# A change to a kernel

A Trainium2 kernel in raw Bass. Each change is traced through the code before it is run; then its result is given, and at the end why.

## The inputs

The reference program's inputs, by name, type and shape:

~~~text
L0_attn_a_x: float32 [8, 512, 256]
L0_attn_a_w_qkv: float32 [256, 768]
L0_attn_a_w_out: float32 [256, 256]
L0_attn_a_pos_bias: float32 [44, 16]
L0_attn_a_scale_embed: float32 [44, 16]
L0_attn_a_if_gain: float32 [16]
L0_attn_b_Wq: float32 [256, 256]
L0_attn_b_bq: float32 [256]
L0_attn_b_Wk: float32 [256, 256]
L0_attn_b_bk: float32 [256]
L0_attn_b_Wv: float32 [256, 256]
L0_attn_b_bv: float32 [256]
L0_attn_b_Wo: float32 [256, 256]
L0_attn_b_bo: float32 [256]
L0_ffn_enc_W: float32 [256, 512]
L0_ffn_enc_b: float32 [512]
L0_ffn_s2c_W: float32 [512, 64]
L0_ffn_s2c_b: float32 [64]
L0_ffn_rW1: float32 [64, 64]
L0_ffn_rb1: float32 [64]
L0_ffn_rW2: float32 [64, 8]
L0_ffn_rb2: float32 [8]
L0_ffn_We1: float32 [8, 64, 256]
L0_ffn_be1: float32 [8, 256]
L0_ffn_We2: float32 [8, 256, 64]
L0_ffn_be2: float32 [8, 64]
L0_ffn_c2s_W: float32 [64, 512]
L0_ffn_c2s_b: float32 [512]
L0_ffn_dec_W: float32 [512, 256]
L0_ffn_dec_b: float32 [256]
L0_ffn_ln_g: float32 [256]
L0_ffn_ln_b: float32 [256]
~~~

## The kernel

This version passes the check below. Parts that the changes do not touch are left out, as marked.

~~~python
import concourse.bass as bass
from concourse import mybir
from concourse.alu_op_type import AluOpType as ALU
from contextlib import ExitStack
from collections import namedtuple
import numpy as np
P = 128
NB, T, D = 8, 512, 256
TT = T // P
KD = D // P
H, HD = 16, 16
HS = 32
HPT = P // HD
NEAR = 41
SLOTS = [NEAR - 1 - s for s in range(NEAR)] + [96, 128, 384]
REF_OF = [NEAR - 1 - s for s in range(NEAR)] + [42, 41, 43]
J = len(SLOTS)
GROUP_J = [16, 16, 12]
NG = len(GROUP_J)
PAD = 384
BW = P + NEAR - 1
FF, M, E, EH = 512, 64, 8, 256
KF = FF // P
NEG = -1.0e30
EPS = 1e-5
PACK_A = [("ident", P), ("pos_bias", 2 * NG), ("w_qkv", KD * 3 * D), ("w_out_a", KD * D), ("gain", KD)]
PACK_B = [
# ... lines 28 to 32 left out
PACK_S = [("pair_sel", (E // 2) * P), ("slot_mask", 4 * HS), ("se", J), ("is_slot", NG * P), ("ahead", T), ("causal", P),
          ("causal_T", P), ("we1", E * EH)]
def columns(names):
    at, n = {}, 0
    for name, w in names:
        at[name] = (n, n + w)
        n += w
    return at, n
AT, KEPT_W = columns(PACK_A + PACK_B)
AT_S, SETUP_W = columns(PACK_S)
A_W = sum(w for _, w in PACK_A)
S_W = SETUP_W - E * EH
Call = namedtuple("Call", "stage i a b f batch")
IN_PAIR = {"A": 2, "B": 2, "F": 4}
SHARED = {"A": "AB", "B": "AB", "F": "F"}
NORM_PHASES = ["stats", "pow", "xn", "turn"]
TILES = [
# ... lines 50 to 54 left out
OUTPUTS = [("on", 0), ("on", 1), ("oNT", 0), ("pr", 0), ("on", 2), ("oNT", 1), ("pr", 1), ("on", 3), ("oNT", 2),
           ("pr", 2), ("oNT", 3), ("pr", 3)]
EXPERTS = [
# ... lines 58 to 61 left out
PHASES = {
# ... lines 63 to 68 left out
WEIGHTS = {
# ... lines 70 to 86 left out
SPAN = {"A": (0, 1), "B": (0, 1), "F": (0.056, 0.916)}
def merged(stages):
    order = []
    for s in stages:
        weights = WEIGHTS["F beside " + stages[0] if s == "F" else s]
        total, done = sum(weights), 0
        for name, w in zip(PHASES[s], weights, strict=True):
            done += w
            first, span = SPAN[s]
            order.append((first + span * done / total, s, name))
    return [(s, name) for _, s, name in sorted(order, key=lambda x: x[0])]
def together(**programs):
    ahead = {s: next(p, None) for s, p in programs.items()}
    for s, name in merged(list(programs)):
        if ahead[s] == name:
            ahead[s] = next(programs[s], None)
    assert not any(ahead.values()), ahead
BANKS = {"A": ([0, 1, 2, 3], [4]), "B": ([0, 1, 2, 3], [4]), "F": ([5, 6, 7], [])}
SHARE = [[(0,), (1,), (2,), (3,)], [(0,), (1,), (2,), (3,)], [(0, 1), (2, 3)], [(0, 1, 2, 3)]]
QUADS = H // 4
STEPS = [(g, k) for g in range(QUADS) for k in range(TT)]
MAX_FILLS = [[(3, 0)], [(2, 0), (0, 3 * P)], [(1, 0)]]
def plan():
    order = {"A": [("xnT", 0), ("xnT", 1)], "B": [("xnT", 0), ("xnT", 1)], "F": [("xnT", 0), ("xnT", 1)]}
    qkv = [("qk", m) for m in range(4)] + [("v", n) for n in range(2)]
    a = order["A"]
    a.extend(qkv + [("sT", g) for g in range(2 * NG)])
    for kind, i in TILES:
        if kind == "tS":
            a.extend([("tS", i, 0), ("tS", i, 1)])
        elif kind == "keys":
            a.extend([("pA", i, q) for q in range(4)] + [("pB", i, q) for q in range(2) if i > 0])
        elif kind != "p":
            a.append((kind, i))
    b = order["B"]
    b.extend(qkv)
    for h in range(H):
        b.extend([("S", h, n) for n in range(len(MAX_FILLS))])
        if h == HPT + 1:
            b.append(("mT", 0))
    b.append(("mT", 1))
    for n in range(len(STEPS) + 1):
        if n < len(STEPS):
            b.extend([("ST", *STEPS[n], m) for m in range(len(SHARE[STEPS[n][1]]))])
        if n > 0 and STEPS[n - 1][1] == 0:
            b.append(("oT", STEPS[n - 1][0]))
    b.extend(OUTPUTS)
    f = order["F"]
    f.extend([("enc", m) for m in range(KF)] + ["cont", "rh", "lg"] + EXPERTS)
    f.extend([("c2s", m) for m in range(KF)] + [("dec", n) for n in range(TT // 2)])
    fills, uses = {}, {}
    for s, names in order.items():
        turn, used, fills[s] = [0, 0], [0] * 8, {}
        for name in names:
            held = int(name[0] == "oT")
            bank = BANKS[s][held][turn[held] % len(BANKS[s][held])]
            turn[held] += 1
            fills[s][name] = (bank, used[bank])
            used[bank] += 1
        uses[s] = used
    return fills, uses
FILLS, USES = plan()
PRODUCTS = [(hf, g, col, r) for hf in range(2) for g in range(NG) for r in range(4) for col in range(GROUP_J[g] // 4)]
FIRST = [hf * J + 16 * g for hf in range(2) for g in range(NG)]
LAST = [n - 1 for n in FIRST[1:]] + [2 * J - 1]
def slot(n):
    _, g, col, r = PRODUCTS[n]
    return 16 * g + 4 * col + r
ATTN_SETUP = 11
DVE_SETUP = 25
PARITY = ("_even", "_odd")
NORM = {"var": 1, "rstd": 1, "xn_ready": TT}
SIGNALS = {
    "A": {
        **NORM, "x_loaded": 16, "vs_shifted": 64, "prod_made": 2 * J,
        "prod_used": 2 * J - len(LAST), "pa_ready": TT,
        "band_written_even": 16 * TT // 2, "band_written_odd": 16 * TT // 2,
        "band_read_even": 16 * TT // 2, "band_read_odd": 16 * TT // 2, "far_ready": TT, "oN_ready": TT,
        "dve_step": 22, "pool_step": 8,
    },
    "B": {
        **NORM, "hi_ready": 4, "r1_ready": 4, "mid_ready": 4, "lo_ready": 4,
        "split_written": 16 * 3, "stack_read": 16 * 13, "maxima_ready": 2,
        "maxima_written_even": 16, "maxima_written_odd": 16, "maxima_read_even": 16, "maxima_read_odd": 16,
        "pv_done": 12, "dve_step": 16,
    },
    "F": {
        **NORM, "var_2": 1, "rstd_2": 1, "lgd_ready": 1, "gexp_ready": 1, "gates_ready": 1, "dect_ready": TT,
        "moe_ready": 1, "cont_lo_ready": 1, "x_ready": 1, "dve_step": 21,
    },
}
def build(nc, x_dram, kept_dram, setup_dram, out_dram):
    fp32, bf16, fp32r = mybir.dt.float32, mybir.dt.bfloat16, mybir.dt.float32r
    ACT = mybir.ActivationFunctionType
    AX = mybir.AxisListType.X
    band_dram = nc.dram_tensor("band", (TT, P * (BW + 1) * H), fp32, kind="Internal").ap()
    maxima_dram = nc.dram_tensor("maxima", (2, 3, HPT, T), bf16, kind="Internal").ap()
    split_dram = nc.dram_tensor("splits", (3, 4 * P, T), bf16, kind="Internal").ap()
    ctx = ExitStack()
    with ctx:
        def sb(name, shape, dt=fp32):
            return ctx.enter_context(nc.sbuf_tensor(name, shape, dt))
        kept = sb("kept", [P, KEPT_W])
        x_in = sb("x_in", [P, TT, D])
# ... lines 191 to 198 left out
        V = sb("V", [P, TT, H, HS])
# ... lines 200 to 204 left out
        q_bias = sb("q_bias", [P, KD])
# ... lines 206 to 216 left out
        ARENA = {"AB": 15300, "F": 8890}
        arena = {k: sb("arena_" + k, [P, n]) for k, n in ARENA.items()}
        taken = {}
        def part(n, of="AB", at=None):
            a = taken.get(of, 0) if at is None else at
            taken[of] = a + n
            assert taken[of] <= ARENA[of], taken[of]
            return arena[of][:, a:a + n]
# ... lines 225 to 228 left out
        RD = 9
# ... lines 230 to 236 left out
        v_near = part((TT - 1) * H * HS).rearrange("p (i h d) -> p i h d", i=TT - 1, h=H)
        far = part(2 * D).rearrange("p (r h d) -> p r h d", r=2, h=H)
        far_t = part(D).rearrange("p (h d) -> p h d", h=H)
        mx = part(TT * H).rearrange("p (i h) -> p i h", i=TT)
        far_den = part(2 * H).rearrange("p (r h) -> p r h", r=2)
        qk32 = part(4 * T, at=0).rearrange("p (m t) -> p m t", m=4)
        split = part(4 * 3 * T // 2).bitcast(bf16).rearrange("p (m s t) -> p m s t", m=4, s=3)
        RS = 2
        p_T = part(RS * 4 * T, at=0).rearrange("p (r c q) -> p r c q", r=RS, c=4)
        oT_all = part(QUADS * T).rearrange("p (g t) -> p g t", g=QUADS)
        q_st = part(H * T // 2).bitcast(bf16).rearrange("p (h t) -> p h t", h=H)
        k_st = part(H * T // 2).bitcast(bf16).rearrange("p (h t) -> p h t", h=H)
        neg_max = part(TT * H).rearrange("p (h i) -> p h i", h=H)
# ... lines 250 to 254 left out
        RH = 8
# ... lines 256 to 281 left out
        def c(name, a=0, n=None):
            lo, hi = AT[name]
            return kept[:, lo + a:hi if n is None else lo + a + n]
        def c3(name, k):
            return c(name).rearrange("p (k n) -> p k n", k=k)
        def s_only(name):
            lo, hi = AT_S[name]
            return setup_only[:, lo:hi]
        ident = c("ident")
        w_qkv, w_out = c3("w_qkv", KD), c3("w_out_a", KD)
        wq, wk, wv, wo = (c3(n, KD) for n in ("wq", "wk", "wv", "wo"))
        enc_w, s2c_w, dec_w = c3("enc_w", KD), c3("s2c_w", KF), c3("dec_w", KF)
        we2 = c("we2").rearrange("p (e k m) -> p e k m", e=E, k=2)
        bank = [ctx.enter_context(nc.psum_tensor(f"bank{i}", [P, T], fp32)) for i in range(8)]
        full = [ctx.enter_context(nc.semaphore(f"bank{i}_full")) for i in range(8)]
        free = [ctx.enter_context(nc.semaphore(f"bank{i}_read")) for i in range(8)]
        sem = {s: {n: ctx.enter_context(nc.semaphore(f"{s}_{n}")) for n in names} for s, names in SIGNALS.items()}
        y_stored = [ctx.enter_context(nc.semaphore("y_stored" + x)) for x in PARITY]
        pack_a_loaded, pack_b_loaded, pack_s_loaded, setup_dve, setup_pool, setup_pe, setup_band = (
            ctx.enter_context(nc.semaphore(n)) for n in ("pack_a_loaded", "pack_b_loaded", "pack_s_loaded", "setup_dve",
                                                         "setup_pool", "setup_pe", "setup_band"))
        SETTLED = (pack_a_loaded, 16)
        def calls_before(u, s):
            return IN_PAIR[s], {"A": u.a, "B": u.b, "F": u.f}[s]
        def nth(u, name, k):
            per, (in_pair, ahead_) = SIGNALS[u.stage][name], calls_before(u, u.stage)
            return sem[u.stage][name], u.i * (in_pair * per) + (ahead_ * per + k)
        def fills_before(u, name):
            n, before = FILLS[u.stage][name]
            counts = [(calls_before(u, s), USES[s][n]) for s in SHARED[u.stage]]
            return n, sum(k * w for (k, _), w in counts), before + sum(a * w for (_, a), w in counts)
        def place(u, name, of=free):
            n, _ = FILLS[u.stage][name]
            return bank[n], of[n]
        def bank_full(u, name):
            n, per_pair, before = fills_before(u, name)
            return full[n], u.i * per_pair + (before + 1)
        def bank_read(u, name):
            n, per_pair, before = fills_before(u, name)
            return free[n], u.i * per_pair + (before + 2)
        def bank_free(u, name):
            n, per_pair, before = fills_before(u, name)
            return free[n], u.i * per_pair + (before + 1)
        def latest(u, names):
            fills = FILLS[u.stage]
            last = {fills[name][0]: name for name in sorted(names, key=lambda x: fills[x][1])}
            return list(last.values())
        def covered(u, name, others):
            return [x for x in latest(u, others) if FILLS[u.stage][x][0] != FILLS[u.stage][name][0]]
        def product_used(u, n):
            if n in LAST:
                return bank_full(u, ("sT", LAST.index(n)))
            return nth(u, "prod_used", sum(k not in LAST for k in range(n + 1)))
        def step_done(u, n):
            g, k = STEPS[n]
            return bank_full(u, ("oT", g)) if k == TT - 1 else nth(u, "pv_done", 3 * g + k + 1)
        def rows_of(dram, u):
            b = u.i * 2 + u.batch
            part_ = dram[b:b + 1] if isinstance(u.i, int) else dram[bass.ds(b, 1), :, :]
            return part_.rearrange("o (i p) n -> p (o i) n", p=P)
        PAIRS = NB // 2
        FIRST_A = Call("A", 0, 0, 0, 0, 0)
        def pair(i):
            return [(Call("A", i, 1, 0, 0, 1), Call("F", i, 0, 0, 0, 0)),
                    (Call("B", i, 2, 0, 0, 0), Call("F", i, 0, 0, 1, 1)),
                    (Call("B", i, 2, 1, 0, 1), Call("F", i, 0, 0, 2, 0)),
                    (Call("A", i, 2, 2, 0, 2), Call("F", i, 0, 0, 3, 1))]
        def rounds(engine, local, causal_, experts):
            def one(attn, moe_call):
                if attn.stage == "A":
                    together(A=local(attn), F=experts(moe_call))
                else:
                    together(B=causal_(attn), F=experts(moe_call))
# ... lines 355 to 365 left out
        def _(sp):
            def load_x(u, batch):
                sp.dma_start(x_in[:], rows_of(x_dram, u._replace(batch=batch))).then_inc(sem["A"]["x_loaded"], 16)
# ... lines 369 to 379 left out
            def local_attention(u):
                sp.wait_ge(*SETTLED)
                sp.wait_ge(*bank_read(u, ("v", 1)))
                vs_shifted = sem["A"]["vs_shifted"]
                sp.dma_start(v_96[0:96, 1:TT], V[32:P, 0:TT - 1]).then_inc(vs_shifted, 16)
# ... lines 385 to 388 left out
                for k, written in ((0, True), (1, True), (0, False), (1, False), (2, True), (2, False), (3, True),
                                   (3, False)):
                    sp.wait_ge(*SETTLED)
                    if written:
                        sp.wait_ge(*nth(u, "pa_ready", k + 1))
# ... lines 394 to 401 left out
                if not (isinstance(u.i, int) and 2 * u.i + u.batch == NB - 1):
                    sp.wait_ge(*SETTLED)
                    sp.wait_ge(*bank_read(u, ("pr", TT - 1)))
                    load_x(u, u.batch + 1)
            def causal_attention(u):
                for s in range(3):
                    sp.wait_ge(*SETTLED)
                    sp.wait_ge(*nth(u, ("hi_ready", "mid_ready", "lo_ready")[s], 4))
                    sp.dma_start(split_dram[s].rearrange("(m p) t -> p m t", p=P), split[:, :, s, :]
                                 ).then_inc(sem["B"]["split_written"], 16)
                sp.wait_ge(*SETTLED)
                sp.wait_ge(*nth(u, "split_written", 16 * 3))
                for slot_, parts in enumerate([(0, 0), (0, 1), (1, 0), (1, 1), (0, 2), (2, 0)]):
                    for half, st in enumerate([q_st, k_st]):
                        src = split_dram[parts[half], half * KD * P:(half + 1) * KD * P]
                        sp.dma_start(st[slot_ * HD:(slot_ + 1) * HD, :, :], src.rearrange("(h d) t -> d h t", d=HD)
                                     ).then_inc(sem["B"]["stack_read"], 16)
                sp.dma_start(k_st[6 * HD:6 * HD + 3, :, :].rearrange("p h (n t) -> p (h n) t", t=P),
                             ones_b[0:3, :].unsqueeze(1).broadcast_to([3, H * TT, P])
                             ).then_inc(sem["B"]["stack_read"], 16)
                for hf in range(2):
                    sp.wait_ge(*SETTLED)
                    sp.wait_ge(*bank_read(u, ("mT", hf)))
                    sp.dma_start(maxima_dram[hf].rearrange("s h t -> (s h) t"), max_T[0:3 * HPT, hf, :]
                                 ).then_inc(sem["B"]["maxima_written" + PARITY[hf]], 16)
                    sp.wait_ge(*SETTLED)
                    sp.wait_ge(*nth(u, "maxima_written" + PARITY[hf], 16))
                    sp.dma_start(q_st[6 * HD:6 * HD + 3, hf * HPT:(hf + 1) * HPT, :], maxima_dram[hf]
                                 ).then_inc(sem["B"]["maxima_read" + PARITY[hf]], 16)
            def store_y(u):
                sp.wait_ge(*SETTLED)
                sp.wait_ge(*nth(u, "x_ready", 1))
                sp.dma_start(rows_of(out_dram, u), x_of[u.batch][:]).then_inc(y_stored[u.batch], 16)
            def one(attn, moe_call):
                (local_attention if attn.stage == "A" else causal_attention)(attn)
                if moe_call.f >= 2:
                    store_y(moe_call)
# ... lines 439 to 450 left out
        def _(pool):
# ... lines 452 to 455 left out
            pool.wait_ge(setup_pool, 4)
            nc.gpsimd.memset(V[:, :, :, HD:HD + 1], 1.0).then_inc(setup_pool, 1)
            pool.wait_ge(setup_pool, 5)
            def power(u, norm, which=""):
                pool.wait_ge(*nth(u, "var" + which, 1))
                nc.gpsimd.tensor_tensor(norm.rstd[:], norm.var[:], minus_half[:], ALU.pow
                                        ).then_inc(sem[u.stage]["rstd" + which], 1)
            def local_attention(u):
                step = [0]
                def link(ins):
                    step[0] += 1
                    ins.then_inc(sem["A"]["pool_step"], 1)
                    pool.wait_ge(*nth(u, "pool_step", step[0]))
# ... lines 469 to 478 left out
                    def p_of(s):
                        return p_nat[:, i % 2, s, :].unsqueeze(2).broadcast_to([P, H, HD])
# ... lines 481 to 494 left out
            def causal_attention(u):
                yield "pow"
                power(u, norms["AB"])
            def experts(u):
                yield "pow"
                power(u, norms["F"])
                yield "pow_2"
                power(u, norms["F"], "_2")
# ... lines 503 to 506 left out
        def _(act):
            act.wait_ge(setup_dve, ATTN_SETUP)
            def read_xnT(u, norm):
                for k in range(KD):
                    act.wait_ge(*bank_full(u, ("xnT", k)))
                    ps, read = place(u, ("xnT", k))
                    nc.scalar.copy(norm.xnT[:, k, :], ps[:]).then_inc(read, 1)
            def read_oNT(u, i):
                act.wait_ge(*bank_full(u, ("oNT", i)))
                ps, read = place(u, ("oNT", i))
                nc.scalar.copy(oNT[:, i % 2, :, :], ps[:, 0:KD * P].rearrange("p (k t) -> p k t", k=KD)
                               ).then_inc(read, 1)
            def local_attention(u):
# ... lines 520 to 532 left out
                for g in range(2 * NG):
# ... lines 534 to 537 left out
                    nc.scalar.activation(sT[0:rows, g, :], ps[0:rows, :], ACT.Identity,
                                         bias=c("pos_bias", g, 1)[0:rows, :]).then_inc(read, 1)
                for kind, i in TILES:
                    if kind not in ("p", "keys", "oT", "oNT"):
                        continue
                    yield (kind, i)
                    if kind == "p":
                        act.wait_ge(*bank_read(u, ("tS", i, 0)))
                        act.wait_ge(*bank_read(u, ("tS", i, 1)))
                        nc.scalar.activation(p_nat[:, i % 2], p_nat[:, i % 2], ACT.Exp
                                             ).then_inc(sem["A"]["pa_ready"], 1)
# ... lines 549 to 554 left out
                    elif kind == "oT":
                        act.wait_ge(*bank_full(u, ("oT", i)))
                        ps, read = place(u, ("oT", i))
                        nc.scalar.copy(oTs[:, i % 2, :], ps[:]).then_inc(read, 1)
                    else:
                        read_oNT(u, i)
            def causal_attention(u):
                yield "turn"
                read_xnT(u, norms["AB"])
                yield "qkv"
                for m in range(4):
                    act.wait_ge(*bank_full(u, ("qk", m)))
                    ps, read = place(u, ("qk", m))
                    if m < KD:
                        nc.scalar.activation(qk32[:, m, :], ps[:], ACT.Identity, bias=q_bias[:, m:m + 1],
                                             scale=HD ** -0.5).then_inc(read, 1)
                    else:
                        nc.scalar.activation(qk32[:, m, :], ps[:], ACT.Identity, bias=c("bk", m - KD, 1)
                                             ).then_inc(read, 1)
                    act.wait_ge(*bank_read(u, ("qk", m)))
                    nc.scalar.copy(split[:, m, 0, :], qk32[:, m, :]).then_inc(sem["B"]["hi_ready"], 1)
                yield "split"
                for m in range(4):
                    act.wait_ge(*nth(u, "r1_ready", m + 1))
                    nc.scalar.copy(split[:, m, 1, :], qk32[:, m, :]).then_inc(sem["B"]["mid_ready"], 1)
                for hf in range(2):
                    yield ("max", HPT // 2) if hf == 0 else "maxT"
                    act.wait_ge(*bank_full(u, ("mT", hf)))
                    ps, read = place(u, ("mT", hf))
                    nc.scalar.copy(max_T[0:3 * HPT, hf, :], ps[0:3 * HPT, 0:T // 2].bitcast(bf16)).then_inc(read, 1)
                for n in range(len(STEPS) + 1):
                    yield ("step", n)
# ... lines 587 to 597 left out
                    if n > 0 and STEPS[n - 1][1] == TT - 1:
                        g = STEPS[n - 1][0]
                        act.wait_ge(*bank_full(u, ("oT", g)))
                        ps, read = place(u, ("oT", g))
                        nc.scalar.copy(oT_all[:, g, :], ps[:]).then_inc(read, 1)
                for i in range(TT):
                    yield ("oNT", i)
# ... lines 605 to 663 left out
        def _(dve):
            setup = [0]
            def once(ins):
                setup[0] += 1
                ins.then_inc(setup_dve, 1)
                dve.wait_ge(setup_dve, setup[0])
# ... lines 670 to 693 left out
            def link(u, ins):
                step[u.stage] += 1
                ins.then_inc(sem[u.stage]["dve_step"], 1)
                dve.wait_ge(*nth(u, "dve_step", step[u.stage]))
            def counted(u):
                assert step[u.stage] == SIGNALS[u.stage]["dve_step"], (u.stage, step)
# ... lines 700 to 716 left out
            def layer_norm(u, src, norm):
                yield from moments(u, src, norm, EPS)
                for i in range(TT):
                    nc.vector.tensor_scalar(norm.xn[:, i, :], src[:, i, :], norm.mv[:, i, 0:1], norm.rstd[:, i:i + 1],
                                            ALU.subtract, ALU.mult).then_inc(sem[u.stage]["xn_ready"], 1)
# ... lines 722 to 738 left out
            def normalise_local(u, i):
                dve.wait_ge(*bank_full(u, ("on", i)))
                ps, read = place(u, ("on", i))
                o = ps[:].rearrange("p (h d) -> p h d", h=H)
                link(u, nc.vector.tensor_tensor(den[:, i % 2, :], o[:, :, HD], far_den[:, i % 2], ALU.add))
                link(u, nc.vector.reciprocal(den[:, i % 2, :], den[:, i % 2, :]))
                dve.wait_ge(*nth(u, "far_ready", i + 1))
                on = oN[:, i % 2, :].rearrange("p (h d) -> p h d", h=H)
                nc.vector.tensor_tensor(on, o[:, :, 0:HD], far[:, i % 2], ALU.add).then_inc(read, 1)
                dve.wait_ge(*bank_read(u, ("on", i)))
                nc.vector.tensor_tensor(on, on, den[:, i % 2, :].unsqueeze(2).broadcast_to([P, H, HD]), ALU.mult
                                        ).then_inc(sem["A"]["oN_ready"], 1)
            def local_attention(u):
                step["A"] = 0
                yield from layer_norm(u, x_in, norms["AB"])
                for n in range(2 * J):
# ... lines 755 to 762 left out
                    nc.vector.tensor_tensor(prod[:, n % RD, :], qT[:, hf, :], kT[:, hf, at:at + T],
                                            ALU.mult).then_inc(sem["A"]["prod_made"], 1)
                for kind, i in TILES:
                    if kind not in ("tS", "keys", "on", "pr"):
# ... lines 767 to 782 left out
                    else:
# ... lines 784 to 787 left out
                        nc.vector.tensor_tensor(x_of[u.batch % 2][:, i, :], ps[:, 0:D], x_in[:, i, :], ALU.add
                                                ).then_inc(read, 1)
                dve.wait_ge(*bank_read(u, ("pr", TT - 1)))
                counted(u)
            def causal_attention(u):
                step["B"] = 0
                x_ = x_of[u.batch]
                yield from layer_norm(u, x_, norms["AB"])
                yield "qkv"
                for n in range(2):
                    dve.wait_ge(*bank_full(u, ("v", n)))
                    ps, read = place(u, ("v", n))
                    for i in range(2):
                        ins = nc.vector.tensor_tensor(
                            V[:, 2 * n + i, :, 0:HD], ps[:, i * D:(i + 1) * D].rearrange("p (h d) -> p h d", h=H),
                            c("bv").rearrange("p (h d) -> p h d", h=H), ALU.add)
                    ins.then_inc(read, 1)
                yield "split"
                for m in range(4):
                    dve.wait_ge(*nth(u, "hi_ready", m + 1))
                    nc.vector.tensor_tensor(qk32[:, m, :], qk32[:, m, :], split[:, m, 0, :], ALU.subtract
                                            ).then_inc(sem["B"]["r1_ready"], 1)
                for m in range(4):
                    dve.wait_ge(*nth(u, "mid_ready", m + 1))
                    nc.vector.tensor_tensor(split[:, m, 2, :], qk32[:, m, :], split[:, m, 1, :], ALU.subtract
                                            ).then_inc(sem["B"]["lo_ready"], 1)
                for h in range(H):
                    if h % 2 == 0:
                        yield ("max", h // 2)
                    for n, tiles in enumerate(MAX_FILLS):
                        dve.wait_ge(*bank_full(u, ("S", h, n)))
                        ps, read = place(u, ("S", h, n))
# ... lines 820 to 823 left out
                    if h % HPT == HPT - 1:
# ... lines 825 to 827 left out
                        for x in latest(u, [("S", h, n) for n in range(len(MAX_FILLS))]):
                            dve.wait_ge(*bank_read(u, x))
                        link(u, nc.vector.tensor_copy(max_parts[:, hf, :, 0, :], nm))
                        link(u, nc.vector.tensor_tensor(rest, nm, max_parts[:, hf, :, 0, :], ALU.subtract))
                        link(u, nc.vector.tensor_copy(max_parts[:, hf, :, 1, :], rest))
                        nc.vector.tensor_tensor(max_parts[:, hf, :, 2, :], rest, max_parts[:, hf, :, 1, :],
                                                ALU.subtract).then_inc(sem["B"]["maxima_ready"], 1)
                for kind, i in OUTPUTS:
                    if kind == "on":
# ... lines 837 to 842 left out
                        nc.vector.tensor_tensor(on, o[:, :, 0:HD], den[:, i % 2, :].unsqueeze(2).broadcast_to([P, H, HD]),
                                                ALU.mult).then_inc(read, 1)
                    elif kind == "pr":
                        yield (kind, i)
                        dve.wait_ge(*bank_full(u, ("pr", i)))
                        ps, read = place(u, ("pr", i))
                        nc.vector.tensor_tensor(x_[:, i, :], ps[:, 0:D], x_[:, i, :], ALU.add).then_inc(read, 1)
                        dve.wait_ge(*bank_read(u, ("pr", i)))
                        link(u, nc.vector.tensor_tensor(x_[:, i, :], x_[:, i, :], c("bo"), ALU.add))
                counted(u)
            def experts(u):
# ... lines 854 to 892 left out
                for p in range(E // 2):
# ... lines 894 to 900 left out
                    if p > 0:
                        dve.wait_ge(*bank_read(u, ("eo", p)))
                        ins = nc.vector.tensor_tensor(moe[:], moe[:], moe_t[:], ALU.add)
                        if p == E // 2 - 1:
# ... lines 905 to 931 left out
                once(nc.vector.memset(t[:], 0.0))
            once(nc.vector.memset(rh[M:M + 1, :], 1.0))
            dve.wait_ge(pack_b_loaded, 32)
            once(nc.vector.tensor_scalar(half_enc_b[:], c("enc_b"), 0.5, None, ALU.mult))
            once(nc.vector.tensor_scalar(half_c2s_b[:], c("c2s_b"), 0.5, None, ALU.mult))
            once(nc.vector.tensor_scalar(q_bias[:], c("bq"), HD ** -0.5, None, ALU.mult))
            once(nc.vector.tensor_scalar(c("s2c_w"), c("s2c_w"), 0.5, None, ALU.mult))
            once(nc.vector.tensor_scalar(c("dec_w"), c("dec_w"), 0.5, None, ALU.mult))
            we1_flat, rounded = we1[:].rearrange("p e n -> p (e n)"), arena["F"][:, SETUP_W:SETUP_W + E * EH]
            once(nc.vector.tensor_copy(rounded.bitcast(fp32r), s_only("we1")))
            once(nc.vector.tensor_copy(we1_flat[0:M, :], s_only("we1")[0:M, :]))
            once(nc.vector.tensor_tensor(we1_flat[M:P, :], s_only("we1")[M:P, :], rounded[M:P, :], ALU.subtract))
            dve.wait_ge(setup_pe, 2)
# ... lines 945 to 949 left out
        def _(pe):
            pe.wait_ge(setup_dve, ATTN_SETUP)
            pe.wait_ge(setup_pool, 5)
            def product(u, name, out, pairs, read=()):
                for x in covered(u, name, read):
                    pe.wait_ge(*bank_read(u, x))
                pe.wait_ge(*bank_free(u, name))
                ps, full_ = place(u, name, full)
                for n, (w, x) in enumerate(pairs):
                    ins = nc.tensor.matmul(out(ps), w, x, start=n == 0, stop=n == len(pairs) - 1)
                ins.then_inc(full_, 1)
            def turn_xn(u, norm):
                pe.wait_ge(*nth(u, "xn_ready", TT))
                for k in range(KD):
                    pe.wait_ge(*bank_free(u, ("xnT", k)))
                    ps, full_ = place(u, ("xnT", k), full)
                    for i in range(TT):
                        ins = nc.tensor.transpose(ps[:, i * P:(i + 1) * P], norm.xn[:, i, k * P:(k + 1) * P], ident)
                    ins.then_inc(full_, 1)
            def xnT_read(u):
                for x in latest(u, [("xnT", k) for k in range(KD)]):
                    pe.wait_ge(*bank_read(u, x))
            def queries_keys_values(u, w_of, v_of):
                xnT_read(u)
# ... lines 974 to 1006 left out
            def turn_scores(u, i):
                for hf in range(2):
                    for x in covered(u, ("tS", i, hf), [("sT", hf * NG + g) for g in range(NG)]):
                        pe.wait_ge(*bank_read(u, x))
                    pe.wait_ge(*bank_free(u, ("tS", i, hf)))
                    ps, full_ = place(u, ("tS", i, hf), full)
                    for g in range(NG):
                        rows = GROUP_J[g] * HPT
                        ins = nc.tensor.transpose(ps[:, g * P:g * P + rows], sT[0:rows, hf * NG + g, i * P:(i + 1) * P],
                                                  ident[0:rows, 0:rows])
                    ins.then_inc(full_, 1)
            def local_attention(u):
# ... lines 1019 to 1037 left out
                for kind, i in TILES:
# ... lines 1039 to 1062 left out
                    elif kind == "oT":
                        for x in covered(u, ("oT", i), [("pA", i, q) for q in range(4)]
                                         + [("pB", i, q) for q in range(2 if i > 0 else 0)]):
                            pe.wait_ge(*bank_read(u, x))
                        pe.wait_ge(*bank_free(u, ("oT", i)))
                        ps, full_ = place(u, ("oT", i), full)
# ... lines 1069 to 1080 left out
            def turn_maxima(u, hf):
                pe.wait_ge(*nth(u, "maxima_ready", hf + 1))
                pe.wait_ge(*bank_free(u, ("mT", hf)))
                ps, full_ = place(u, ("mT", hf), full)
                nc.tensor.matmul(ps[:, 0:P], ident_b[:], causal[:], start=True, stop=True)
                for i in range(TT):
                    ins = nc.tensor.transpose(ps[0:3 * HPT, i * P // 2:(i + 1) * P // 2].bitcast(bf16),
                                              max_parts[:, hf, i, :, :].rearrange("p s h -> p (s h)"), ident_b[:])
                ins.then_inc(full_, 1)
            def causal_attention(u):
# ... lines 1091 to 1093 left out
                queries_keys_values(u, lambda m, k: (wq, wk)[m // KD][:, k, (m % KD) * P:(m % KD + 1) * P],
                                    lambda k: wv[:, k, :])
                K = 6 * HD
                for h in range(H):
                    if h % 2 == 0:
                        yield ("max", h // 2)
                    if h == 0:
                        pe.wait_ge(*nth(u, "stack_read", 16 * 13))
                    for n, tiles in enumerate(MAX_FILLS):
                        pe.wait_ge(*bank_free(u, ("S", h, n)))
                        ps, full_ = place(u, ("S", h, n), full)
                        for i, at in tiles:
                            nc.tensor.matmul(ps[:, at:at + (i + 1) * P], q_st[0:K, h, i * P:(i + 1) * P],
                                             k_st[0:K, h, 0:(i + 1) * P], start=True, stop=False,
# ... lines 1108 to 1115 left out
                for n in range(len(STEPS) + 1):
                    yield ("step", n)
                    if n == 0:
                        for x in latest(u, [("v", 0), ("v", 1)]):
                            pe.wait_ge(*bank_read(u, x))
                    if n < len(STEPS):
                        g, k = STEPS[n]
                        w = T - k * P
                        if k == 0 and g % 2 == 0:
                            pe.wait_ge(*nth(u, "maxima_read" + PARITY[g // 2], 16))
                        for m, cols in enumerate(SHARE[k]):
                            pe.wait_ge(*bank_free(u, ("ST", g, k, m)))
                            ps, full_ = place(u, ("ST", g, k, m), full)
                            for at, col in enumerate(cols):
                                h = 4 * g + col
# ... lines 1131 to 1136 left out
                    if n > 0:
                        g, k = STEPS[n - 1]
                        w = T - k * P
                        for x in latest(u, [("ST", g, k, m) for m in range(len(SHARE[k]))]):
                            pe.wait_ge(*bank_read(u, x))
                        if k == 0:
                            pe.wait_ge(*bank_free(u, ("oT", g)))
                            ps_o, full_o = place(u, ("oT", g), full)
                        for col in range(4):
                            ins = nc.tensor.matmul(ps_o[HS * col:HS * (col + 1), k * P:T], V[:, k, 4 * g + col, :],
                                                   p_T[:, (n - 1) % RS, col, 0:w], start=k == 0, stop=k == TT - 1,
                                                   skip_group_check=True)
                        ins.then_inc(full_o if k == TT - 1 else sem["B"]["pv_done"], 1)
                for kind, i in OUTPUTS:
                    yield (kind, i)
# ... lines 1152 to 1229 left out
            ins.then_inc(setup_pe, 1)
            pe.wait_ge(setup_dve, DVE_SETUP)
            rounds(pe, local_attention, causal_attention, experts)
def lay_out(a):
    def rows(w, k):
        return w.reshape(k, P, -1).transpose(1, 0, 2).reshape(P, -1)
    def padded(w):
        out = np.zeros((P,) + w.shape[1:], np.float32)
        out[:w.shape[0]] = w
        return out.reshape(P, -1)
    def spread(v):
        return np.broadcast_to(v[None, :], (P, v.shape[0]))
    A, B, F = ({k[len(p):]: v for k, v in a.items() if k.startswith(p)} for p in ("L0_attn_a_", "L0_attn_b_", "L0_ffn_"))
# ... lines 1243 to 1248 left out
    bias = np.zeros((P, 2, NG), np.float32)
# ... lines 1250 to 1253 left out
            ahead[16 * g + j, :SLOTS[16 * g + j]] = NEG
            for hf in range(2):
                bias[at, hf, g] = A["pos_bias"][REF_OF[16 * g + j], hf * HPT:(hf + 1) * HPT]
    pair_ = np.zeros((P, E // 2, P), np.float32)
    for e in range(E):
        pair_[[e, E + e, 2 * E + e], e // 2, (e % 2) * M:(e % 2 + 1) * M] = 1.0
    parts = {
        "ident": np.eye(P, dtype=np.float32), "slot_mask": slot_mask, "is_slot": is_slot, "ahead": ahead,
        "pos_bias": bias,
        "se": np.tile(A["scale_embed"][REF_OF].T, (HPT, 1)), "w_qkv": rows(A["w_qkv"], KD),
        "w_out_a": rows(A["w_out"], KD), "gain": np.repeat(A["if_gain"], HD).reshape(KD, P).T,
        "wq": rows(B["Wq"], KD), "wk": rows(B["Wk"], KD), "wv": rows(B["Wv"], KD), "wo": rows(B["Wo"], KD),
        "bq": B["bq"].reshape(KD, P).T, "bk": B["bk"].reshape(KD, P).T, "bv": spread(B["bv"]), "bo": spread(B["bo"]),
        "enc_w": rows(F["enc_W"], KD), "enc_b": F["enc_b"].reshape(KF, P).T, "s2c_w": rows(np.concatenate([F["s2c_W"], F["s2c_W"]], axis=1), KF),
        "s2c_b": np.tile(F["s2c_b"], 2)[:, None], "rw1": padded(F["rW1"]), "rb1": padded(F["rb1"][:, None]),
        "rw2": padded(np.concatenate([F["rW2"], F["rb2"][None]])),
        "we1": np.tile(F["We1"].transpose(1, 0, 2), (2, 1, 1)), "be1": F["be1"].reshape(2 * E, P).T,
        "we2": F["We2"].reshape(E, 2, P, M).transpose(2, 0, 1, 3), "be2": F["be2"].reshape(E // 2, 2 * M).T,
        "c2s_w": np.concatenate([F["c2s_W"], F["c2s_W"]]), "c2s_b": F["c2s_b"].reshape(KF, P).T,
# ... lines 1273 to 1278 left out
    return tuple(np.concatenate([np.ascontiguousarray(parts[n]).reshape(P, w) for n, w in names], axis=1)
                 for names in (PACK_A + PACK_B, PACK_S))
def kernel(**inputs):
    import concourse.bacc as _bacc
    from concourse.bass_utils import run_bass_kernel_spmd as _run
    a = {k: np.asarray(v) for k, v in inputs.items()}
    kept, setup_ = lay_out(a)
    arrays = {"x": np.ascontiguousarray(a["L0_attn_a_x"]), "kept_pack": kept, "setup_pack": setup_}
    nc = _bacc.Bacc("TRN2", target_bir_lowering=False, num_devices=1)
    args = [nc.dram_tensor(n, v.shape, mybir.dt.float32, kind="ExternalInput").ap() for n, v in arrays.items()]
    args.append(nc.dram_tensor("out", (NB, T, D), mybir.dt.float32, kind="ExternalOutput").ap())
    build(nc, *args)
    r = _run(nc, [arrays], core_ids=[0])
    return r.results[0]["out"]
~~~

## The check

Each version is built for the chip and then run in the instruction-level simulator with its race detector on. The run must end, and the outputs must be finite and agree with the reference within bounds. A version can fail by a data race, a semaphore race, a deadlock, NaN or inf, wrong values, a read of memory that it has not written, or a refusal by the build. The simulator fills memory that was never written with NaN and refuses most reads of bytes that still belong to an earlier tile. The race detector takes semaphore waits and drains, with what follows from them, as order. Queue order serves between TensorE's matmuls and transposes, except in the row-tile case below; on another engine it does not order a compute instruction's write after an earlier compute instruction's read, whatever the distance. It also counts as data races, when nothing orders them, two engines on one PSUM bank and 32-partition quadrant, reads included; two matmuls from different row tiles of one tiling mode into one bank and quadrant; and two Pool instructions in which different Q7 cores both read or both write the same 16 partitions, the cores being counted from each operand's start partition. A wait on an engine's compute instruction covers its earlier compute instructions. Most reads of SBUF or PSUM bytes last written under another tensor's name are refused, padding included.

## Change 1, to the kernel above

~~~diff
--- before.py
+++ after.py
@@ -104,6 +104,7 @@
 BANKS = {"A": ([0, 1, 2, 3], [4]), "B": ([0, 1, 2, 3], [4]), "F": ([5, 6, 7], [])}
 SHARE = [[(0,), (1,), (2,), (3,)], [(0,), (1,), (2,), (3,)], [(0, 1), (2, 3)], [(0, 1, 2, 3)]]
 QUADS = H // 4
+STACK = [(0, 0), (0, 1), (0, 2), (1, 0), (1, 1), (2, 0)]
 STEPS = [(g, k) for g in range(QUADS) for k in range(TT)]
 MAX_FILLS = [[(3, 0)], [(2, 0), (0, 3 * P)], [(1, 0)]]
 def plan():
@@ -153,7 +154,7 @@
     _, g, col, r = PRODUCTS[n]
     return 16 * g + 4 * col + r
 ATTN_SETUP = 11
-DVE_SETUP = 25
+DVE_SETUP = 26
 PARITY = ("_even", "_odd")
 NORM = {"var": 1, "rstd": 1, "xn_ready": TT}
 SIGNALS = {
@@ -165,8 +166,8 @@
         "dve_step": 22, "pool_step": 8,
     },
     "B": {
-        **NORM, "hi_ready": 4, "r1_ready": 4, "mid_ready": 4, "lo_ready": 4,
-        "split_written": 16 * 3, "stack_read": 16 * 13, "maxima_ready": 2,
+        **NORM, "hi_ready": 4, "mid_ready": 4, "lo_ready": 4, "ones_set": 16,
+        "split_written": 16 * 2 * len(STACK), "stack_read": 16 * 2 * QUADS, "maxima_ready": 2,
         "maxima_written_even": 16, "maxima_written_odd": 16, "maxima_read_even": 16, "maxima_read_odd": 16,
         "pv_done": 12, "dve_step": 16,
     },
@@ -181,7 +182,7 @@
     AX = mybir.AxisListType.X
     band_dram = nc.dram_tensor("band", (TT, P * (BW + 1) * H), fp32, kind="Internal").ap()
     maxima_dram = nc.dram_tensor("maxima", (2, 3, HPT, T), bf16, kind="Internal").ap()
-    split_dram = nc.dram_tensor("splits", (3, 4 * P, T), bf16, kind="Internal").ap()
+    stack_dram = nc.dram_tensor("stacks", (2, len(STACK), P, KD * T), bf16, kind="Internal").ap()
     ctx = ExitStack()
     with ctx:
         def sb(name, shape, dt=fp32):
@@ -240,7 +241,7 @@
         mx = part(TT * H).rearrange("p (i h) -> p i h", i=TT)
         far_den = part(2 * H).rearrange("p (r h) -> p r h", r=2)
         qk32 = part(4 * T, at=0).rearrange("p (m t) -> p m t", m=4)
-        split = part(4 * 3 * T // 2).bitcast(bf16).rearrange("p (m s t) -> p m s t", m=4, s=3)
+        split = part(4 * 3 * T // 2).bitcast(bf16).rearrange("p (s m t) -> p s m t", m=4, s=3)
         RS = 2
         p_T = part(RS * 4 * T, at=0).rearrange("p (r c q) -> p r c q", r=RS, c=4)
         oT_all = part(QUADS * T).rearrange("p (g t) -> p g t", g=QUADS)
@@ -407,18 +408,23 @@
                 for s in range(3):
                     sp.wait_ge(*SETTLED)
                     sp.wait_ge(*nth(u, ("hi_ready", "mid_ready", "lo_ready")[s], 4))
-                    sp.dma_start(split_dram[s].rearrange("(m p) t -> p m t", p=P), split[:, :, s, :]
-                                 ).then_inc(sem["B"]["split_written"], 16)
-                sp.wait_ge(*SETTLED)
-                sp.wait_ge(*nth(u, "split_written", 16 * 3))
-                for slot_, parts in enumerate([(0, 0), (0, 1), (1, 0), (1, 1), (0, 2), (2, 0)]):
-                    for half, st in enumerate([q_st, k_st]):
-                        src = split_dram[parts[half], half * KD * P:(half + 1) * KD * P]
-                        sp.dma_start(st[slot_ * HD:(slot_ + 1) * HD, :, :], src.rearrange("(h d) t -> d h t", d=HD)
-                                     ).then_inc(sem["B"]["stack_read"], 16)
+                    for side in range(2):
+                        for slot_, parts in enumerate(STACK):
+                            if parts[side] == s:
+                                sp.dma_start(stack_dram[side, slot_].rearrange("p (m t) -> p m t", m=KD),
+                                             split[:, s, side * KD:(side + 1) * KD, :]
+                                             ).then_inc(sem["B"]["split_written"], 16)
                 sp.dma_start(k_st[6 * HD:6 * HD + 3, :, :].rearrange("p h (n t) -> p (h n) t", t=P),
                              ones_b[0:3, :].unsqueeze(1).broadcast_to([3, H * TT, P])
-                             ).then_inc(sem["B"]["stack_read"], 16)
+                             ).then_inc(sem["B"]["ones_set"], 16)
+                sp.wait_ge(*SETTLED)
+                sp.wait_ge(*nth(u, "split_written", 16 * 2 * len(STACK)))
+                for g in range(QUADS):
+                    for side, st in enumerate([q_st, k_st]):
+                        rows_ = stack_dram[side].rearrange("s p c -> (s p c)").rearrange(
+                            "(r h t) -> r h t", r=len(STACK) * HD, h=H)
+                        sp.dma_start(st[0:len(STACK) * HD, 4 * g:4 * g + 4, :], rows_[:, 4 * g:4 * g + 4, :]
+                                     ).then_inc(sem["B"]["stack_read"], 16)
                 for hf in range(2):
                     sp.wait_ge(*SETTLED)
                     sp.wait_ge(*bank_read(u, ("mT", hf)))
@@ -565,18 +571,13 @@
                 for m in range(4):
                     act.wait_ge(*bank_full(u, ("qk", m)))
                     ps, read = place(u, ("qk", m))
-                    if m < KD:
-                        nc.scalar.activation(qk32[:, m, :], ps[:], ACT.Identity, bias=q_bias[:, m:m + 1],
-                                             scale=HD ** -0.5).then_inc(read, 1)
-                    else:
-                        nc.scalar.activation(qk32[:, m, :], ps[:], ACT.Identity, bias=c("bk", m - KD, 1)
-                                             ).then_inc(read, 1)
-                    act.wait_ge(*bank_read(u, ("qk", m)))
-                    nc.scalar.copy(split[:, m, 0, :], qk32[:, m, :]).then_inc(sem["B"]["hi_ready"], 1)
+                    bias = q_bias[:, m:m + 1] if m < KD else c("bk", m - KD, 1)
+                    nc.scalar.activation(split[:, 0, m, :], ps[:], ACT.Identity, bias=bias
+                                         ).then_inc(sem["B"]["hi_ready"], 1)
                 yield "split"
                 for m in range(4):
-                    act.wait_ge(*nth(u, "r1_ready", m + 1))
-                    nc.scalar.copy(split[:, m, 1, :], qk32[:, m, :]).then_inc(sem["B"]["mid_ready"], 1)
+                    act.wait_ge(*bank_read(u, ("qk", m)))
+                    nc.scalar.copy(split[:, 1, m, :], qk32[:, m, :]).then_inc(sem["B"]["mid_ready"], 1)
                 for hf in range(2):
                     yield ("max", HPT // 2) if hf == 0 else "maxT"
                     act.wait_ge(*bank_full(u, ("mT", hf)))
@@ -794,6 +795,17 @@
                 x_ = x_of[u.batch]
                 yield from layer_norm(u, x_, norms["AB"])
                 yield "qkv"
+                for m in range(4):
+                    dve.wait_ge(*nth(u, "hi_ready", m + 1))
+                    ps, read = place(u, ("qk", m))
+                    nc.vector.scalar_tensor_tensor(
+                        out=qk32[:, m, :], in0=ps[:], scalar=q_bias[:, m:m + 1] if m < KD else c("bk", m - KD, 1),
+                        in1=split[:, 0, m, :], op0=ALU.add, op1=ALU.subtract).then_inc(read, 1)
+                yield "split"
+                for m in range(4):
+                    dve.wait_ge(*nth(u, "mid_ready", m + 1))
+                    nc.vector.tensor_tensor(split[:, 2, m, :], qk32[:, m, :], split[:, 1, m, :], ALU.subtract
+                                            ).then_inc(sem["B"]["lo_ready"], 1)
                 for n in range(2):
                     dve.wait_ge(*bank_full(u, ("v", n)))
                     ps, read = place(u, ("v", n))
@@ -802,15 +814,6 @@
                             V[:, 2 * n + i, :, 0:HD], ps[:, i * D:(i + 1) * D].rearrange("p (h d) -> p h d", h=H),
                             c("bv").rearrange("p (h d) -> p h d", h=H), ALU.add)
                     ins.then_inc(read, 1)
-                yield "split"
-                for m in range(4):
-                    dve.wait_ge(*nth(u, "hi_ready", m + 1))
-                    nc.vector.tensor_tensor(qk32[:, m, :], qk32[:, m, :], split[:, m, 0, :], ALU.subtract
-                                            ).then_inc(sem["B"]["r1_ready"], 1)
-                for m in range(4):
-                    dve.wait_ge(*nth(u, "mid_ready", m + 1))
-                    nc.vector.tensor_tensor(split[:, m, 2, :], qk32[:, m, :], split[:, m, 1, :], ALU.subtract
-                                            ).then_inc(sem["B"]["lo_ready"], 1)
                 for h in range(H):
                     if h % 2 == 0:
                         yield ("max", h // 2)
@@ -935,6 +938,7 @@
             once(nc.vector.tensor_scalar(half_enc_b[:], c("enc_b"), 0.5, None, ALU.mult))
             once(nc.vector.tensor_scalar(half_c2s_b[:], c("c2s_b"), 0.5, None, ALU.mult))
             once(nc.vector.tensor_scalar(q_bias[:], c("bq"), HD ** -0.5, None, ALU.mult))
+            once(nc.vector.tensor_scalar(c("wq"), c("wq"), HD ** -0.5, None, ALU.mult))
             once(nc.vector.tensor_scalar(c("s2c_w"), c("s2c_w"), 0.5, None, ALU.mult))
             once(nc.vector.tensor_scalar(c("dec_w"), c("dec_w"), 0.5, None, ALU.mult))
             we1_flat, rounded = we1[:].rearrange("p e n -> p (e n)"), arena["F"][:, SETUP_W:SETUP_W + E * EH]
@@ -1097,8 +1101,8 @@
                 for h in range(H):
                     if h % 2 == 0:
                         yield ("max", h // 2)
-                    if h == 0:
-                        pe.wait_ge(*nth(u, "stack_read", 16 * 13))
+                    if h % 4 == 0:
+                        pe.wait_ge(*nth(u, "stack_read", 16 * 2 * (h // 4 + 1)))
                     for n, tiles in enumerate(MAX_FILLS):
                         pe.wait_ge(*bank_free(u, ("S", h, n)))
                         ps, full_ = place(u, ("S", h, n), full)
@@ -1121,6 +1125,8 @@
                     if n < len(STEPS):
                         g, k = STEPS[n]
                         w = T - k * P
+                        if n == 0:
+                            pe.wait_ge(*nth(u, "ones_set", 16))
                         if k == 0 and g % 2 == 0:
                             pe.wait_ge(*nth(u, "maxima_read" + PARITY[g // 2], 16))
                         for m, cols in enumerate(SHARE[k]):
@@ -1257,13 +1263,14 @@
     pair_ = np.zeros((P, E // 2, P), np.float32)
     for e in range(E):
         pair_[[e, E + e, 2 * E + e], e // 2, (e % 2) * M:(e % 2 + 1) * M] = 1.0
+    by_dim = np.arange(D).reshape(HPT, KD, HD).transpose(1, 2, 0).reshape(D)
     parts = {
         "ident": np.eye(P, dtype=np.float32), "slot_mask": slot_mask, "is_slot": is_slot, "ahead": ahead,
         "pos_bias": bias,
         "se": np.tile(A["scale_embed"][REF_OF].T, (HPT, 1)), "w_qkv": rows(A["w_qkv"], KD),
         "w_out_a": rows(A["w_out"], KD), "gain": np.repeat(A["if_gain"], HD).reshape(KD, P).T,
-        "wq": rows(B["Wq"], KD), "wk": rows(B["Wk"], KD), "wv": rows(B["Wv"], KD), "wo": rows(B["Wo"], KD),
-        "bq": B["bq"].reshape(KD, P).T, "bk": B["bk"].reshape(KD, P).T, "bv": spread(B["bv"]), "bo": spread(B["bo"]),
+        "wq": rows(B["Wq"][:, by_dim], KD), "wk": rows(B["Wk"][:, by_dim], KD), "wv": rows(B["Wv"], KD), "wo": rows(B["Wo"], KD),
+        "bq": B["bq"][by_dim].reshape(KD, P).T, "bk": B["bk"][by_dim].reshape(KD, P).T, "bv": spread(B["bv"]), "bo": spread(B["bo"]),
         "enc_w": rows(F["enc_W"], KD), "enc_b": F["enc_b"].reshape(KF, P).T, "s2c_w": rows(np.concatenate([F["s2c_W"], F["s2c_W"]], axis=1), KF),
         "s2c_b": np.tile(F["s2c_b"], 2)[:, None], "rw1": padded(F["rW1"]), "rb1": padded(F["rb1"][:, None]),
         "rw2": padded(np.concatenate([F["rW2"], F["rb2"][None]])),
~~~

### Trace

**Step 1. Hunks in order.**
- `STACK`: six slot pairs, reordered to (0,0),(0,1),(0,2),(1,0),(1,1),(2,0).
- `DVE_SETUP` 25 to 26.
- `SIGNALS["B"]`: `r1_ready` removed; `ones_set` 16 added; `split_written` 48 to 16·2·6 = 192; `stack_read` 208 to 16·2·4 = 128.
- `split_dram` becomes `stack_dram` (2, 6, 128, 1024) bf16.
- `split` view goes from (m s t) to (s m t), same size.
- SP: twelve DMAs to `stack_dram`, the ones DMA, then eight DMAs into `q_st`/`k_st`.
- ACT: writes `split[:, 0, m]` from PSUM, then `split[:, 1, m]` from `qk32`.
- DVE: `scalar_tensor_tensor` reads the qk banks, writes `qk32` and frees the banks; the v evacuation moves after the low split.
- DVE setup scales `wq`.
- PE: waits on `stack_read` every fourth head and on `ones_set` at step 0.
- `lay_out`: `by_dim` permutes Wq, Wk, bq, bk.

**Step 2. Does the new DRAM layout put head and dimension where PE expects them?** `by_dim` has new index m·128 + d·8 + a and original index a·32 + m·16 + d, so head h = 2a+m and dimension d. Partition p = 8d+a, chunk m, is stored at p·1024 + m·512 + t = d·8192 + (2a+m)·512 + t. The read view "(r h t)" has a row of 16·512 = 8192, and one slot is 128·1024 = 131072 = 16 rows. Hence row r = 16·slot + d, column h. First: d=0, h=0 at 0. Middle: d=3, h=5 (a=2, m=1) at 26·1024+512 = 27136 = 3·8192+5·512. Last: d=15, h=15 (a=7, m=1) at 127·1024+512 = 130560 = 15·8192+15·512. The layout holds. Slot order changes only the row order, alike on both sides.

**Step 3. Scale.** ACT drops `scale=HD ** -0.5`, and setup multiplies `c("wq")` by 0.25 after `pack_b_loaded`. `q_bias` is already 0.25·bq, so the value agrees. PE enters `rounds` only after `pe.wait_ge(setup_dve, DVE_SETUP)`; one added `once` gives 26. The added `once` sits after the `pack_b_loaded` wait among the others. Hidden setup waits cannot be checked here.

**Step 4. Can ACT and DVE meet on one PSUM bank?** The fills of B are xnT on 0,1; qk0..3 on 2,3,0,1; v0, v1 on 2,3. ACT reads qk m and increments `hi_ready`; DVE waits `nth(u, "hi_ready", m + 1)` before reading the same bank. For m=0, ACT may already be on bank 3 while DVE is on bank 2. DVE alone now increments `read`, once per fill, so `USES` stays balanced. PE's v0 on bank 2 waits `bank_free`, which is that DVE increment. No collision. The operands of `scalar_tensor_tensor` are one PSUM tensor, one SBUF tensor and an SBUF [P,1] scalar, within the one-PSUM-input limit.

**Step 5. Arena reuse.** `qk32` is columns 0..2048; `split[0]` is 2048..3072, `split[1]` 3072..4096, `split[2]` 4096..5120. They overlie `p_T` (0..4096) and `oT_all` (4096..6144). DVE now writes `qk32`, but behind `hi_ready`, which follows ACT's `bank_full` of qk, which follows PE's earlier matmuls in queue order. Against the previous B call, SP's split DMAs are covered by `split_written`, then by `stack_read` waited to its full 128 at h=12 by PE. For the internal chain, ACT's middle copy waits `bank_read` of qk m, incremented by the DVE write of `qk32`; DVE's low write waits `mid_ready`. Closed by these waits.

**Step 6. Deadlock through the moved v evacuation?** DVE does qk residuals, then low parts (needing `mid_ready`), then v. ACT's middle copies need only the residuals. PE's v0 and v1 need banks 2 and 3 freed by qk0 and qk1. PE's S fills wait for v's banks in phase "max", later than "split". No cycle appears in the printed lines.

**Step 7. Ones.** The ones DMA writes rows 96..98 of `k_st`. It is issued after `lo_ready`, so after earlier PE reads. S uses rows `0:K` with K=96; the printed `n == 0` wait on `ones_set` precedes ST. One DMA per call owns that semaphore, and the value 16 is its full count. Closed.

**Step 8. `split_written`.** Twelve DMAs share it: three sides-with-part-0 per side at s=0 (six), four at s=1, two at s=2. The only wait is for 192, the whole amount, so no partial count is relied on. The reads of `stack_dram` follow that wait.

**Step 9. `stack_read`: does each partial wait name particular DMAs?** SP runs `for g in range(QUADS): for side, st in ...: sp.dma_start(...).then_inc(sem["B"]["stack_read"], 16)` with no wait inside the loop. Eight DMAs can be in flight on one semaphore. PE waits, with the call's base 0, for 32 at h=0, 64 at h=4, 96 at h=8, 128 at h=12 (`16 * 2 * (h // 4 + 1)`). Before the change the sole wait was for all 13 DMAs, 208.

Each DMA raises the count from up to 16 engines that finish separately. The Trainium skill's DMA page says that two DMAs in flight sharing one semaphore let a wait for 16·(k+1) pass before DMA k has landed, and that completion is not FIFO per issuing engine. At h=0 the value 32 may be made of, say, 12 from the q DMA of g=0, 12 from its k DMA and 8 from the g=1 pair. A middle wait, 64 at h=4, can likewise be filled from the g=2 and g=3 DMAs. Only 128 is unambiguous.

**Step 10. Does anything else order g=0 before its S matmuls?** Between the wait and `q_st[0:K, h, ...]` PE has only `bank_free`, which concerns PSUM. SP's `SETTLED` wait is on `pack_a_loaded`, long met, and stands before the loop. No line separates g=0's DMAs from g=1's. The suspicion follows through: the increments that can meet the wait for 32 are not determined. It carries an unordered read of `q_st`/`k_st` with it.

**Step 11. Weighing.** Layout, scaling, PSUM hand-over, arena reuse and the ones row hold in the printed lines. The single fault is the partial `stack_read` wait on a shared DMA semaphore. It is present on every call that runs B, independent of timing. The check names it directly: a wait that different increments can meet. The resulting data race on the stacks is its consequence and ranks second. The forecast is a semaphore race at the first B call, at the wait for 32.

Verdict before the run: it fails with a semaphore race (chance of passing: 5 in 100).

### Result

The version failed with a semaphore race.

~~~text
SemaphoreRace: PE (I-8531) waits for semaphore $140 B_stack_read >= 32, which can be met by SP (I-193) (incremented it to 16), SP (I-194) (incremented it to 32) and also by SP (I-199) (incremented it to 112), SP (I-200) (incremented it to 128): on hardware the wait may pass after either.
~~~

## Trying a fix

Step 9 found it. PE I-8531 is its wait for `B_stack_read` >= 32, and SP I-193 and I-194 can meet it, as can I-199 and I-200, which bring the count to 112 and 128. Each quad needs a semaphore counting only its own pair.

~~~diff
--- before.py
+++ after.py
@@ -168,5 +168,6 @@
     "B": {
         **NORM, "hi_ready": 4, "mid_ready": 4, "lo_ready": 4, "ones_set": 16,
-        "split_written": 16 * 2 * len(STACK), "stack_read": 16 * 2 * QUADS, "maxima_ready": 2,
+        "split_written": 16 * 2 * len(STACK), "maxima_ready": 2,
+        **{f"stack_read_{g}": 16 * 2 for g in range(QUADS)},
         "maxima_written_even": 16, "maxima_written_odd": 16, "maxima_read_even": 16, "maxima_read_odd": 16,
         "pv_done": 12, "dve_step": 16,
@@ -425,5 +426,5 @@
                             "(r h t) -> r h t", r=len(STACK) * HD, h=H)
                         sp.dma_start(st[0:len(STACK) * HD, 4 * g:4 * g + 4, :], rows_[:, 4 * g:4 * g + 4, :]
-                                     ).then_inc(sem["B"]["stack_read"], 16)
+                                     ).then_inc(sem["B"][f"stack_read_{g}"], 16)
                 for hf in range(2):
                     sp.wait_ge(*SETTLED)
@@ -1103,5 +1104,5 @@
                         yield ("max", h // 2)
                     if h % 4 == 0:
-                        pe.wait_ge(*nth(u, "stack_read", 16 * 2 * (h // 4 + 1)))
+                        pe.wait_ge(*nth(u, f"stack_read_{h // 4}", 16 * 2))
                     for n, tiles in enumerate(MAX_FILLS):
                         pe.wait_ge(*bank_free(u, ("S", h, n)))
~~~

Each wait now asks for the full 32 of its quad's two DMAs, so no other quad can fill it. The next call's increments follow PE's four waits through the qk fills, `hi_ready` and SP. Three semaphores are added. The risk left is a left-out line that still uses `stack_read`, or a second fault behind this one, such as an order or value in the moved evacuations. Chance of passing: 86 in 100.

The patched version passed the check.

The run confirms that a semaphore per quad ends the reported race, and nothing behind it showed; the patched version was not run on a chip. It is a cure: each wait takes its pair's full 32, and no wait is added. The overlap of later quads' DMAs with earlier heads stays, at the price of three semaphores. `split_written` is waited for in full and `ones_set` counts one DMA per call, so neither needs mending.

## Why change 1 failed

The rule is in the Trainium skill's DMA page: completion is not FIFO per issuing engine, and DMAs in flight that share a semaphore let a partial wait pass early. Before the change the one wait took all 13 DMAs, so no other increment could fill it. A chip would be exposed too: the page reports stale reads from this pattern, and PE could multiply stale `q_st` or `k_st` rows.

The trace in hindsight. Step 9 decided it, and step 10 rightly found no other order.

The result confirms the wait for 32; the trace's data race on the stacks as a consequence is not reported. The patched version's run raises nothing against layout, scaling, bank hand-over or the ones row, though no run tested those hunks alone. Step 3's setup order and step 6's freedom from a cycle rested partly on left-out lines.

To carry over. When one wait for all DMAs on a semaphore is split into growing partial thresholds, check whether an increment that a wait does not count is ordered after that wait or after all the increments it counts. If neither holds, give each group waited for its own semaphore, or issue the later group only after the earlier one's full count has arrived.
